# A change to a kernel

A Trainium2 kernel in raw Bass. Each change is traced through the code before it is run; then its result is given, and at the end why.

## The inputs

From the reference program:

~~~python
kernel_name = 'mk_early_fusion_d2_tok_img256_r4_63069a'
~~~

The reference program's inputs, by name, type and shape:

~~~text
x: float32 [8, 64, 64, 64]
txt: float32 [8, 128, 64]
L0_tok_Wq: float32 [64, 64]
L0_tok_bq: float32 [64]
L0_tok_Wk: float32 [64, 64]
L0_tok_bk: float32 [64]
L0_tok_Wv: float32 [64, 64]
L0_tok_bv: float32 [64]
L0_tok_Wo: float32 [64, 64]
L0_tok_bo: float32 [64]
L0_attn_Win: float32 [64, 64]
L0_attn_bin_: float32 [64]
L0_attn_Wout: float32 [64, 64]
L0_attn_bout: float32 [64]
L0_attn_A: float32 [4, 64, 64]
L0_attn_Bm: float32 [4, 64, 64]
L0_attn_Cm: float32 [4, 64, 64]
L0_attn_Dm: float32 [4, 64, 64]
L0_ffn_attention_mask: float32 [8, 1, 1, 1024]
L0_ffn_wr: float32 [64, 1]
L0_ffn_br: float32 [1]
L0_ffn_w1: float32 [64, 256]
L0_ffn_b1: float32 [256]
L0_ffn_w2: float32 [256, 64]
L0_ffn_b2: float32 [64]
L1_attn_Wq: float32 [64, 256]
L1_attn_Wk: float32 [64, 256]
L1_attn_Wv: float32 [64, 256]
L1_attn_Wo: float32 [256, 64]
L1_attn_bo: float32 [64]
L1_ffn_Wr: float32 [64, 64]
L1_ffn_br: float32 [64]
L1_ffn_W1: float32 [64, 64, 128]
L1_ffn_b1: float32 [64, 128]
L1_ffn_W2: float32 [64, 128, 64]
L1_ffn_b2: float32 [64, 64]
~~~

## The kernel

This version passes the check below. Parts that the changes do not touch are left out, as marked.

~~~python
import numpy as np
import concourse.bass as bass
from concourse import mybir
from contextlib import ExitStack
F32 = mybir.dt.float32
BF16 = mybir.dt.bfloat16
I32 = mybir.dt.int32
U32 = mybir.dt.uint32
ALU = mybir.AluOpType
ACT = mybir.ActivationFunctionType
AX = mybir.AxisListType
B, D, IMG = 8, 64, 64
GS, NH = 8, 8
WIN = (IMG // GS) ** 2
KWIN = GS * GS
TXT = 128
T = WIN + TXT
TOK = B * T
PAIRS = B // 2
CHUNKS = WIN // 2
CK = 16
L = T // CK
NPAIR = L // 2
SSM_LAYERS = 4
EPS = 1e-5
HID = 4 * D
CAP = T // 2 - 1
AH, AD = 8, 32
HALF = T // 2
TILES = TOK // HALF
UNIT = 4 * HALF
UNITS = 6 * B
E, EH = 64, 128
EW = EH + D
BLK = 64
NBLK = (2 * TOK + E * (BLK - 1)) // BLK // 8 * 8 + 8
GB = 8
GROUPS = NBLK // GB
SLOTS = NBLK * BLK
WTOK = [("ident", 128), ("tok_WqT", 128), ("tok_Wk", 128), ("tok_WvT", 128), ("tok_WoT", 128),
        ("tok_bq", 1), ("tok_bk", 1), ("tok_bv", 1), ("tok_bo", 1), ("headsel", 16), ("headsel8", 8), ("mean", 1)]
WA = [("A", 64), ("AT", 64), ("BB", 128), ("C", 64)]
WSSM = [("WinT", 128), ("bin", 64), ("WoutT", 128), ("bout", 64)] + [(f"DT{l}", 128) for l in range(SSM_LAYERS)]
WFFN = [("wr", 64), ("br", 1), ("w1", HID), ("b1", 2), ("w2", 128), ("b2", 64), ("sameb", 128), ("isck", CK)]
WEXP = [("Wo", 2 * D), ("bo", D), ("Wr", E), ("rbr", E)]
WMOE = [("b2", D), ("before_e", E), ("upto_e", E), ("iota_m", NBLK), ("steps", TOK // BLK), ("ones", 128)]
WBIT = [("before", 128), ("ones_b", 128), ("iota_e", E)]
def offsets(cols):
    at, out = 0, {}
    for name, n in cols:
        out[name] = (at, n)
        at += n
    return out, at
def build(nc, d, out, stage=9):
    with ExitStack() as ctx:
        def sb(name, shape, dt=F32):
            return ctx.enter_context(nc.sbuf_tensor(name, shape, dt))
        def sem(name):
            return ctx.enter_context(nc.semaphore(name))
        def packed(name, cols, parts=128):
            at, n = offsets(cols)
            t = sb("w_" + name, [parts, n])
            return t, (lambda key: t[:, at[key][0]:at[key][0] + at[key][1]])
        bank = [ctx.enter_context(nc.psum_tensor(f"bank{i}", [128, 512], F32)) for i in range(8)]
        img_tok = nc.dram_tensor("tokens_in", (B, T, D), F32, kind="Internal").ap()
        w_tok, wt = packed("tok", WTOK)
# ... lines 67 to 69 left out
        ident = wt("ident")
        def wa(key, l):
            at, n = offsets(WA)[0][key]
            return w_a[:, l, at:at + n]
        big = sb("big", [128, 3 * IMG * IMG])
        pixels = [big[:, IMG * IMG * u:IMG * IMG * (u + 1)] for u in range(3)]
        xw = [sb(f"windows{u}", [128, WIN, KWIN]) for u in range(2)]
        xT = [sb(f"xT{u}", [128, CHUNKS * 128]) for u in range(2)]
        q_mean = sb("q_mean", [128, PAIRS, WIN])
        heads = sb("heads", [128, 6 * 512])
        q_head = heads[:, 0:1024].rearrange("p (n j) -> p n j", j=16)
        qk_sb = heads[:, 1024:2048]
        qb_sb = sb("qb_sb", [128, 8])
        sT_sb = sb("sT_sb", [128, CHUNKS, 16])
        sc_sb = sb("sc_sb", [128, 8, 64])
# ... lines 85 to 88 left out
        cx_sb = heads[:, 2048:2560].rearrange("p (n h) -> p n h", h=8)
        vm_sb = heads[:, 2560:3072].rearrange("p (n h) -> p n h", h=8)
        ctx_sb = sb("ctx_sb", [128, WIN])
        hT_sb = sb("hT_sb", [128, WIN])
        hn_sb = sb("hn_sb", [64, PAIRS, 128])
        Z = sb("Z", [64, SSM_LAYERS, L, 65])
        pw = sb("pw", [64, 6, SSM_LAYERS, 2, 64])
        R = sb("R", [64, SSM_LAYERS, 4, L])
        KZ = sb("KZ", [128, SSM_LAYERS, 2 * L])
        WS = sb("WS", [128, SSM_LAYERS, NPAIR, 64])
# ... lines 99 to 124 left out
        XS = sb("XS", [64, 4, B, CK])
        x2 = over(0, [128, L, D])
        G = over(0, [128, 2, 2, NPAIR * 128])
# ... lines 128 to 132 left out
        earlier = sb("earlier", [128, L, T], BF16)
# ... lines 134 to 141 left out
        QT = over(3, [128, 2, 2, T])
        KT = over(3, [128, 2, 2, 4, T])
        V = over(4, [HALF, 2, 2, AH, AD + 1])
        S = over(5, [HALF, 3, UNIT])
        S_max = over(1, [HALF, 3, 4])
        PT = over(4, [HALF, 2, UNIT])
# ... lines 148 to 153 left out
        x_slots = nc.dram_tensor("x_slots", (SLOTS, D), F32, kind="Internal").ap()
        y_slots = nc.dram_tensor("y_slots", (SLOTS, D), F32, kind="Internal").ap()
# ... lines 156 to 169 left out
        OH = over(4, [128, 3, L, E], BF16)
# ... lines 171 to 181 left out
        def wb(key):
            at, n = offsets(WBIT)[0][key]
            return w_bit[:, at:at + n]
        def we(key):
            at, n = offsets(WEXP)[0][key]
            return w_exp[:, at:at + n]
        s = {n: sem(n) for n in """wssm_in txt_in consts_set dve_own cbar_ps pow_ps pow_ready z_ps z_ready mt_ps mt_ready r_ps r_ready
            xw_ready q_ready qp_ps qhead_ready qk_ps qk_ready qb_ready xT_ps xT_ready sT_ps sT_ready sc_ps centered
            exped probs pT_ps pT_ready cx_ps cx_ready v_ps ctx_ready o_ps hT_ready hn_ps hn_ready ln_centered
            ln_squared ln_var ln_rstd u_ready uT_ps uTa_ready uTb_ready lin_ps f_ps x_copied xs_ready c_ps y_ready
            gelu_ready hLb_ready wout_ps h_ready ff1_ps ff1_ready ff2_ps wexp_ready wall_ps wall_ready x3_ready xN_ps
# ... lines 193 to 202 left out
        xs = [sem(f"pixels{p}_in") for p in range(PAIRS)]
        LATE = 16 * (6 if stage >= 5 else 4)
        LEVELS = [(2, 1, 1), (4, 2, 2), (8, 4, 4), (12, 8, 4), (24, 12, 12), (48, 24, 24)]
        AT = {m: i for i, (m, _, _) in enumerate(LEVELS)}
        WROW = 2 * L
        def nat(m, l):
            return wa("A", l) if m == 1 else pw[:, AT[m], l, 0, :]
        def tra(m, l):
            return wa("AT", l) if m == 1 else pw[:, AT[m], l, 1, :]
        def flat(t):
            return t[:, :, :].rearrange("p i h -> p (i h)")
        def half_bank(t, k):
            return t[:, 0:8, :] if k == 0 else t[:, 8:L, :]
        def bank_tokens(k, two):
            n = 8 if k == 0 else L - 8
            return bank[two + k][:, 0:64 * n].rearrange("p (i h) -> p i h", h=D)
        def mt_bank(l):
            return 1 + 2 * (l % 3)
        def rows(k):
            return 8 if k == 0 else L - 8
        def unit_shape(n):
            return (4, HALF) if n % 3 == 0 else (2, T)
        def unit_of(n):
            slot = n % 6
            return 4 * (slot // 3) + (0, 0, 2)[slot % 3], int(slot % 3 > 0)
        def tokens_of(k):
            return xN[:, :, :, 4 * k:4 * k + 4].rearrange("p b k i -> p (b k) i")
        block = ctx.enter_context(nc.Block())
        @block.sync
        def _(sp):
            sp.dma_start(w_tok[:, :], d["w_tok"]).then_inc(s["first_in"], 16)
            sp.dma_start(w_a[:, :, :], d["w_a"]).then_inc(s["first_in"], 16)
            for p in range(PAIRS):
                if p >= 3:
                    sp.wait_ge(s["xw_ready"], 8 * (p - 2))
                sp.dma_start(pixels[p % 3][:, :], d["x"][2 * p:2 * p + 2].rearrange("b c w h -> (b c) (w h)"))\
                    .then_inc(xs[p], 16)
            sp.dma_start(img_tok[:, WIN:T, :], d["txt"]).then_inc(s["txt_in"], 16)
            sp.dma_start(w_ssm[:, :], d["w_ssm"]).then_inc(s["wssm_in"], 16)
            sp.dma_start(w_ffn[:, :], d["w_ffn"]).then_inc(s["ffn_in"], 16)
            sp.dma_start(earlier[:, :, :], d["earlier"]).then_inc(s["ffn_in"], 16)
            for p in range(PAIRS):
                sp.wait_ge(s["hn_ready"], p + 1)
                sp.dma_start(img_tok[2 * p:2 * p + 2, 0:WIN, :].rearrange("b n c -> n b c"),
                             hn_sb[:, p, :].rearrange("n (b c) -> n b c", b=2)).then_inc(s["res_out"], 16)
            sp.wait_ge(s["res_out"], 16 * PAIRS)
            sp.wait_ge(s["txt_in"], 16)
            sp.dma_start(flat(hL), img_tok.rearrange("b (k i) h -> (b k) (i h)", i=L)).then_inc(s["res_in"], 16)
            if stage >= 4:
# ... lines 252 to 293 left out
            if stage <= 3:
                sp.wait_ge(s["h2_ready"] if stage == 3 else s["h_ready"] if stage == 2 else s["res_in"], 1 if stage > 1 else 16)
                sp.dma_start(out.rearrange("b (k i) h -> (b k) (i h)", i=L), flat(hL)).then_inc(s["out_done"], 16)
                sp.wait_ge(s["out_done"], 16)
        @block.gpsimd
        def _(pool):
            pool.memset(zero[:, :], 0.0).then_inc(s["zero_set"], 1)
            pool.memset(pT_sb[:, :, :, :], 0.0).then_inc(s["consts_set"], 1)
            pool.memset(KZ[:, :, :], 0.0).then_inc(s["consts_set"], 1)
            pool.memset(XS[:, :, :, :], 0.0).then_inc(s["consts_set"], 1)
            pool.memset(mhalf[:, :], -0.5).then_inc(s["consts_set"], 1)
            for p in range(PAIRS):
                pool.wait_ge(xs[p], 16)
                if p >= 2:
                    pool.wait_ge(s["sT_ps"], p - 1)
                    pool.wait_ge(s["q_ready"], p - 1)
                for gw in range(8):
                    pool.tensor_copy(xw[p % 2][:, 8 * gw:8 * gw + 8, :].rearrange("p gh (r s) -> p gh r s", r=GS),
                                     pixels[p % 3][:, 512 * gw:512 * gw + 512].rearrange("p (r gh s) -> p gh r s", r=GS, gh=8))\
                        .then_inc(s["xw_ready"], 1)
            pool.wait_ge(s["consts_set"], 4)
            if stage < 2:
                return
            def inv_std(n):
                pool.wait_ge(s["ln_var"], n + 1)
                pool.tensor_tensor(rstd[:, :], ln_v[:, :], mhalf[:, 0:L], ALU.pow).then_inc(s["ln_rstd"], 1)
            inv_std(0)
            pool.wait_ge(s["ln_centered"], 1)
            pool.wait_ge(s["wssm_in"], 16)
            pool.tensor_tensor(flat(hL).rearrange("p (i h) -> p i h", h=D), hL[:, :, :],
                               ws("bout").unsqueeze(1).broadcast_to([128, L, D]), ALU.add).then_inc(s["hLb_ready"], 1)
            for n in range(1, 6):
                inv_std(n)
            if stage < 3:
                return
            inv_std(6)
            pool.wait_ge(s["x2_ready"], 1)
            pool.tensor_tensor(hs[:, :, :], hL[:, :, :], x2[:, :, :], ALU.add).then_inc(s["hx_ready"], 1)
            if stage < 4:
                return
            inv_std(7)
            pool.memset(KT[:, :, :, :, :], 0.0).then_inc(s["ones_set"], 1)
            pool.memset(V[:, :, :, :, AD:AD + 1], 1.0).then_inc(s["ones_set"], 1)
            pool.wait_ge(s["res_in"], 32)
            pool.wait_ge(s["late_in"], LATE)
            pool.tensor_tensor(hN[:, :, :], hN[:, :, :], we("bo")[0:HALF, :].unsqueeze(1).broadcast_to([HALF, TILES, D]),
                               ALU.add).then_inc(s["hb_ready"], 1)
            if stage < 5:
                return
            inv_std(8)
            pool.wait_ge(s["h3_ready"], B)
            pool.wait_ge(s["ln_rstd"], 9)
            pool.memset(xT_sb[64:65, :, :], 1.0).then_inc(s["moe_consts"], 1)
            pool.wait_ge(s["slots_zeroed"], 16)
            pool.wait_ge(s["addr_ready"], 1)
            for k in range(2):
                for i in range(L):
                    pool.indirect_dma_start(x_slots, bass.IndirectOffsetOnAxis(addr[:, k, i:i + 1], 0), x4[:, i, :], None)\
                        .then_inc(scattered[(12 * k + i) // 4], 16)
            pool.wait_ge(s["y_stored"], 1)
            for i in range(L):
                for k in range(2):
                    pool.indirect_dma_start(y_back[:, k, i, :], None, y_slots, bass.IndirectOffsetOnAxis(addr[:, k, i:i + 1], 0))\
                        .then_inc(gathered[i // 2], 16)
        @block.scalar
        def _(act):
            copy = nc.scalar.copy
            for n in range(len(LEVELS)):
                act.wait_ge(s["pow_ps"], n + 1)
                copy(pw[:, n, :, :, :].rearrange("p l a n -> p (l a n)"), bank[0][0:64, :]).then_inc(s["pow_ready"], 1)
            def x_blocks(p):
                for g in range(CHUNKS // 4):
                    act.wait_ge(s["xT_ps"], 8 * p + g + 1)
                    if p >= 2:
                        act.wait_ge(s["cx_ps"], p - 1)
                    copy(xT[p % 2][:, 512 * g:512 * g + 512], bank[g % 2][:, :]).then_inc(s["xT_ready"], 1)
            x_blocks(0)
            for p in range(PAIRS):
                act.wait_ge(s["qk_ps"], p + 1)
                if p:
                    act.wait_ge(s["sT_ps"], p)
                copy(qk_sb[:, 0:512], bank[4][:, :])
                copy(qk_sb[:, 512:1024], bank[5][:, :]).then_inc(s["qk_ready"], 1)
                if p + 1 < PAIRS:
                    x_blocks(p + 1)
                act.wait_ge(s["centered"], p + 1)
                nc.scalar.activation(pr_sb[:, :, :], sc_sb[:, :, :], ACT.Exp, scale=float(D // NH) ** -0.5)\
                    .then_inc(s["exped"], 1)
                act.wait_ge(s["cx_ps"], p + 1)
                if p:
                    act.wait_ge(s["v_ps"], p)
                for b in range(2):
                    for k in range(2):
                        last = copy(cx_sb[64 * b:64 * b + 64, 32 * k:32 * k + 32, :],
                                    bank[2 + k][64 * b:64 * b + 64, :].rearrange("p (n b h) -> p n b h", b=2, h=8)[:, :, b, :])
                last.then_inc(s["cx_ready"], 1)
                act.wait_ge(s["hn_ps"], p + 1)
                copy(hn_sb[:, p, :], bank[6][0:64, 256:384]).then_inc(s["hn_ready"], 1)
            if stage < 2:
                return
            def squares(n, src):
                act.wait_ge(s["ln_centered"], n + 1)
                nc.scalar.activation(sq[:, :, :], src, ACT.Square).then_inc(s["ln_squared"], 1)
            def u_blocks(r):
                act.wait_ge(s["uT_ps"], r + 1)
                copy(uT[:, 0:512], bank[0][:, :]).then_inc(s["uTa_ready"], 1)
# ... lines 400 to 428 left out
            def query(b):
                act.wait_ge(s["QKV_ps"], 3 * b + 1)
                nc.scalar.activation(QT[:, b % 2, :, :].rearrange("p m t -> p (m t)"), bank[0][:, 0:2 * T], ACT.Copy,
                                     scale=float(AD) ** -0.5).then_inc(s["Q_ready"], 1)
# ... lines 433 to 485 left out
        def _(dve):
            done = [0]
            def link(ins):
                done[0] += 1
                ins.then_inc(s["dve_own"], 1)
                dve.wait_ge(s["dve_own"], done[0])
# ... lines 492 to 494 left out
            for l in range(SSM_LAYERS):
                copy(Z[:, l, 0, 0:64], ident[0:64, 0:64])
            dve.wait_ge(s["cbar_ps"], 1)
            copy(Z[:, :, 0, 64], bank[7][0:64, 0:SSM_LAYERS]).then_inc(s["z_ready"], 1)
            for n, m in enumerate((1, 2, 4, 8)):
                k = min(m, L - m)
                dve.wait_ge(s["z_ps"], n + 1)
                for l in range(SSM_LAYERS):
                    ins = copy(Z[:, l, m:m + k, :], bank[1 + l][0:64, 0:65 * k].rearrange("p (j n) -> p j n", n=65))
                ins.then_inc(s["z_ready"], 1)
            dve.wait_ge(s["z_ready"], 5)
            copy(R[:, :, 0, :], Z[:, :, :, 64]).then_inc(s["r_ready"], 1)
            def mt_copies(l):
                dve.wait_ge(s["mt_ps"], l + 1)
                k = mt_bank(l)
                for half in range(2):
                    q = slice(64 * half, 64 * half + 64)
                    odd = 1 - half
                    copy(WS[q, l, 0:4, :], bank[k][q, :].rearrange("p (j a n) -> p j a n", a=2, n=64)[:, :, odd, :])
                    copy(WS[q, l, 4:6, :], bank[k + 1][q, 0:256].rearrange("p (j a n) -> p j a n", a=2, n=64)[:, :, odd, :])
                    ins = copy(KZ[q, l, L + half:2 * L - 1 + half], bank[k + 1][q, 256:256 + L - 1])
                ins.then_inc(s["mt_ready"], 1)
            dve.wait_ge(s["consts_set"], 4)
            for l in range(SSM_LAYERS):
                mt_copies(l)
            for k in range(1, 4):
                dve.wait_ge(s["r_ps"], k)
                copy(R[:, :, k, :], bank[7][0:64, 0:SSM_LAYERS * L].rearrange("p (l j) -> p l j", j=L)).then_inc(s["r_ready"], 1)
            def means(p):
                for gw in range(8):
                    dve.wait_ge(s["xw_ready"], 8 * p + gw + 1)
                    ins = red(q_mean[:, p, :].rearrange("p (g w c) -> p g c w", g=4, w=2)[:, gw // 2, 4 * (gw % 2):4 * (gw % 2) + 4, :],
                              xw[p % 2][:, 8 * gw:8 * gw + 8, :].rearrange("p (c w) k -> p c w k", w=2), AX.X, ALU.add)
                link(ins)
                ts(q_mean[:, p, :], q_mean[:, p, :], 1.0 / KWIN, None, ALU.mult).then_inc(s["q_ready"], 1)
            means(0)
            for p in range(PAIRS):
                dve.wait_ge(s["qp_ps"], p + 1)
                nc.vector.scalar_tensor_tensor(
                    q_head[:, :, :], bank[6][:, 0:WIN].unsqueeze(2).broadcast_to([128, WIN, 16]), wt("tok_bq"),
                    wt("headsel").unsqueeze(1).broadcast_to([128, WIN, 16]), ALU.add, ALU.mult).then_inc(s["qhead_ready"], 1)
                dve.wait_ge(s["qk_ps"], p + 1)
                copy(qb_sb[:, :], bank[6][:, 64:72]).then_inc(s["qb_ready"], 1)
                dve.wait_ge(s["sT_ps"], p + 1)
                for w in range(2):
                    for k in range(2):
                        ins = copy(sT_sb[64 * w:64 * w + 64, 16 * k:16 * k + 16, :],
                                   bank[2 + k][64 * w:64 * w + 64, :].rearrange("p (c w j) -> p c w j", w=2, j=16)[:, :, w, :])
                ins.then_inc(s["sT_ready"], 1)
                dve.wait_ge(s["sc_ps"], p + 1)
                dve.wait_ge(s["qb_ready"], p + 1)
                link(tt(sc_sb[:, :, :], bank[5][:, :].rearrange("p (g k) -> p g k", k=64),
                        qb_sb[:, :].unsqueeze(2).broadcast_to([128, 8, 64]), ALU.add))
                link(red(mx_sb[:, :], sc_sb[:, :, :], AX.X, ALU.max))
                tt(sc_sb[:, :, :], sc_sb[:, :, :], mx_sb[:, :].unsqueeze(2).broadcast_to([128, 8, 64]), ALU.subtract)\
                    .then_inc(s["centered"], 1)
                dve.wait_ge(s["exped"], p + 1)
                link(red(sm_sb[:, :], pr_sb[:, :, :], AX.X, ALU.add))
                link(nc.vector.reciprocal(sm_sb[:, :], sm_sb[:, :]))
                tt(pr_sb[:, :, :], pr_sb[:, :, :], sm_sb[:, :].unsqueeze(2).broadcast_to([128, 8, 64]), ALU.mult)\
                    .then_inc(s["probs"], 1)
                dve.wait_ge(s["pT_ps"], p + 1)
                if p:
                    dve.wait_ge(s["cx_ps"], p)
                for w in range(2):
                    ins = copy(pT_sb[64 * w:64 * w + 64, :, w, :],
                               bank[7][64 * w:64 * w + 64, :].rearrange("p (c j) -> p c j", j=16))
                ins.then_inc(s["pT_ready"], 1)
                if p + 1 < PAIRS:
                    means(p + 1)
                dve.wait_ge(s["v_ps"], p + 1)
                link(tt(vm_sb[:, :, :], bank[4][:, :].rearrange("p (n h) -> p n h", h=8),
                        wt("headsel8").unsqueeze(1).broadcast_to([128, WIN, 8]), ALU.mult))
                link(red(ctx_sb[:, :], vm_sb[:, :, :], AX.X, ALU.add))
                ts(ctx_sb[:, :], ctx_sb[:, :], wt("tok_bv"), None, ALU.add).then_inc(s["ctx_ready"], 1)
                dve.wait_ge(s["o_ps"], p + 1)
                link(ts(ctx_sb[:, :], bank[6][:, 128:192], wt("tok_bo"), None, ALU.add))
                order = "p (g c w) -> p g c w"
                tt(hT_sb[:, :].rearrange(order, g=4, w=2), ctx_sb[:, :].rearrange(order, g=4, w=2),
                   q_mean[:, p, :].rearrange("p (g w c) -> p g c w", g=4, w=2), ALU.add).then_inc(s["hT_ready"], 1)
            if stage < 2:
                return
            def norm(n, src, dst, then):
                link(red(ln_s[:, :], src, AX.X, ALU.add))
                link(ts(ln_m[:, :], ln_s[:, :], 1.0 / D, None, ALU.mult))
                tt(xc[:, :, :], src, ln_m[:, :].unsqueeze(2).broadcast_to([128, L, D]), ALU.subtract)\
                    .then_inc(s["ln_centered"], 1)
                dve.wait_ge(s["ln_squared"], n + 1)
                link(red(ln_q[:, :], sq[:, :, :], AX.X, ALU.add))
                ts(ln_v[:, :], ln_q[:, :], 1.0 / D, EPS, ALU.mult, ALU.add).then_inc(s["ln_var"], 1)
                dve.wait_ge(s["ln_rstd"], n + 1)
                dve.wait_ge(s["ln_centered"], n + 1)
                tt(dst, xc[:, :, :], rstd[:, :].unsqueeze(2).broadcast_to([128, L, D]), ALU.mult).then_inc(s[then], 1)
            def u_blocks(r):
                dve.wait_ge(s["uT_ps"], r + 1)
                copy(uT[:, 512:768], bank[1][:, 0:256]).then_inc(s["uTb_ready"], 1)
# ... lines 591 to 664 left out
            def value(b):
                dve.wait_ge(s["QKV_ps"], 3 * b + 3)
                copy(V[:, b % 2, :, :, 0:AD], bank[0][0:HALF, :].rearrange("p (a h d) -> p a h d", a=2, h=AH))\
                    .then_inc(s["V_ready"], 1)
# ... lines 669 to 792 left out
        def _(pe):
            def mm(out, lhsT, rhs, start=True, stop=True, **kw):
                return nc.tensor.matmul(out, lhsT, rhs, start=start, stop=stop, **kw)
            def transpose(out, in_, n):
                return nc.tensor.transpose(out, in_, ident[0:n, 0:n])
# ... lines 798 to 801 left out
            def level(n):
                m, a, b = LEVELS[n]
                if n:
                    pe.wait_ge(s["pow_ready"], n)
                for l in range(SSM_LAYERS):
                    mm(bank[0][0:64, 128 * l:128 * l + 64], tra(a, l), nat(b, l))
                    ins = mm(bank[0][0:64, 128 * l + 64:128 * l + 128], nat(b, l), tra(a, l))
                ins.then_inc(s["pow_ps"], 1)
            def extend(n):
                m = 1 << n
                k = min(m, L - m)
                pe.wait_ge(s["z_ready"], n + 1)
                for l in range(SSM_LAYERS):
                    ins = mm(bank[1 + l][0:64, 0:65 * k], nat(m, l), Z[:, l, 0:k, :])
                ins.then_inc(s["z_ps"], 1)
            for n in range(4):
                level(n)
                extend(n)
            level(4)
            pe.wait_ge(s["z_ready"], 5)
            for l in range(SSM_LAYERS):
                if l == 3:
                    pe.wait_ge(s["mt_ready"], 1)
                k = mt_bank(l)
                mm(bank[k][:, :], wa("BB", l), Z[:, l, 0:8, 0:64])
                mm(bank[k + 1][:, 0:256], wa("BB", l), Z[:, l, 8:12, 0:64])
                mm(bank[k + 1][:, 256:256 + L - 1], wa("BB", l), Z[:, l, 0:L - 1, 64]).then_inc(s["mt_ps"], 1)
            level(5)
            pe.wait_ge(s["pow_ready"], 6)
            for k in range(1, 4):
                pe.wait_ge(s["r_ready"], k)
                for l in range(SSM_LAYERS):
                    ins = mm(bank[7][0:64, L * l:L * l + L], nat(48, l), R[:, l, k - 1, :])
                ins.then_inc(s["r_ps"], 1)
            def chunk(p, c):
                return xw[p % 2][:, 2 * c:2 * c + 2, :].rearrange("p n k -> p (n k)")
            def x_blocks(p):
                for g in range(CHUNKS // 4):
                    pe.wait_ge(s["xw_ready"], 8 * p + g + 1)
                    n = 8 * p + g
                    if n >= 2:
                        pe.wait_ge(s["xT_ready"], n - 1)
                    for k in range(4):
                        ins = transpose(bank[g % 2][:, 128 * k:128 * k + 128], chunk(p, 4 * g + k), 128)
                    ins.then_inc(s["xT_ps"], 1)
            x_blocks(0)
            for p in range(PAIRS):
                pe.wait_ge(s["q_ready"], p + 1)
                if p:
                    pe.wait_ge(s["hn_ready"], p)
                    pe.wait_ge(s["hT_ready"], p)
                mm(bank[6][:, 0:WIN], wt("tok_WqT"), q_mean[:, p, :]).then_inc(s["qp_ps"], 1)
                pe.wait_ge(s["qhead_ready"], p + 1)
                if p:
                    pe.wait_ge(s["centered"], p)
                    pe.wait_ge(s["ctx_ready"], p)
                qh = q_head[:, :, :].rearrange("p n j -> p (n j)")
                mm(bank[4][:, :], wt("tok_Wk"), qh[:, 0:512])
                mm(bank[5][:, :], wt("tok_Wk"), qh[:, 512:1024])
                for g in range(4):
                    for w in range(2):
                        ins = mm(bank[6][:, 64 + 2 * g + w:65 + 2 * g + w], qh[:, 128 * (2 * g + w):128 * (2 * g + w) + 128],
                                 wt("tok_bk"))
                ins.then_inc(s["qk_ps"], 1)
                pe.wait_ge(s["qk_ready"], p + 1)
                if p:
                    pe.wait_ge(s["cx_ready"], p)
                for c in range(CHUNKS):
                    ins = mm(bank[2 + c // 16][:, 32 * (c % 16):32 * (c % 16) + 32], chunk(p, c),
                             qk_sb[:, :].rearrange("p (g w c j) -> p g c w j", g=4, w=2, c=8)[:, c // 8, c % 8])
                ins.then_inc(s["sT_ps"], 1)
                pe.wait_ge(s["sT_ready"], p + 1)
                for g in range(4):
                    ins = transpose(bank[5][:, 128 * g:128 * g + 128],
                                    sT_sb[:, 8 * g:8 * g + 8, :].rearrange("p c j -> p (c j)"), 128)
                ins.then_inc(s["sc_ps"], 1)
                if p + 1 < PAIRS:
                    x_blocks(p + 1)
                pe.wait_ge(s["probs"], p + 1)
                for g in range(4):
                    ins = transpose(bank[7][:, 128 * g:128 * g + 128],
                                    pr_sb[:, 2 * g:2 * g + 2, :].rearrange("p w k -> p (w k)"), 128)
                ins.then_inc(s["pT_ps"], 1)
                pe.wait_ge(s["pT_ready"], p + 1)
                pe.wait_ge(s["xT_ready"], 8 * (p + 1))
                for c in range(CHUNKS):
                    ins = mm(bank[2 + c // 16][:, 32 * (c % 16):32 * (c % 16) + 32],
                             xT[p % 2][:, 128 * c:128 * c + 128], pT_sb[:, c, :, :].rearrange("p w j -> p (w j)"))
                ins.then_inc(s["cx_ps"], 1)
                pe.wait_ge(s["cx_ready"], p + 1)
                mm(bank[4][:, :], wt("tok_WvT"), cx_sb[:, :, :].rearrange("p n h -> p (n h)")).then_inc(s["v_ps"], 1)
                pe.wait_ge(s["ctx_ready"], p + 1)
                mm(bank[6][:, 128:192], wt("tok_WoT"), ctx_sb[:, :]).then_inc(s["o_ps"], 1)
                pe.wait_ge(s["hT_ready"], p + 1)
                transpose(bank[6][0:64, 256:384], hT_sb[:, :], 128).then_inc(s["hn_ps"], 1)
            if stage < 2:
                return
            def u_blocks(r, src):
                for j in range(NPAIR):
                    ins = transpose(bank[j // 4][:, 128 * (j % 4):128 * (j % 4) + 128],
                                    src[:, 2 * j:2 * j + 2, :].rearrange("p i h -> p (i h)"), 128)
                ins.then_inc(s["uT_ps"], 1)
            def u(j):
                return uT[:, 128 * j:128 * j + 128]
            def project(w):
                for j in range(NPAIR):
                    ins = mm(bank[2 + j // 4][:, 128 * (j % 4):128 * (j % 4) + 128], u(j), w)
                return ins
# ... lines 910 to 912 left out
            pe.wait_ge(s["uTb_ready"], 1)
            pe.wait_ge(s["wssm_in"], 16)
            project(ws("WinT")).then_inc(s["lin_ps"], 1)
            pe.wait_ge(s["u_ready"], 2)
            u_blocks(1, hs)
            pe.wait_ge(s["mt_ready"], 4)
            pe.wait_ge(s["r_ready"], 4)
            for l in range(SSM_LAYERS):
                pe.wait_ge(s["uTa_ready"], l + 2)
                pe.wait_ge(s["uTb_ready"], l + 2)
# ... lines 923 to 984 left out
            def tokens(b):
                return xN[:, b, :, :].rearrange("p k i -> p (k i)")
# ... lines 987 to 1062 left out
            def blocks64(src, then):
                for i in range(L):
                    ins = transpose(bank[i // 4][0:64, 128 * (i % 4):128 * (i % 4) + 128], src[:, i, :], 128)
                ins.then_inc(s[then], 1)
# ... lines 1067 to 1118 left out
DEBUG_STAGE = 9
# ... lines 1120 to 1127 left out
def _diag2(m):
    out = np.zeros((128, 128), np.float32)
    out[:64, :64] = m
    out[64:, 64:] = m
    return out
def _twice(v):
    return np.concatenate([v, v], axis=0)
def _row(v, parts=128):
    return np.broadcast_to(np.reshape(v, (1, -1)), (parts, v.size))
# ... lines 1137 to 1184 left out
def kernel(**inputs):
# ... lines 1186 to 1191 left out
    for name, v in feeds.items():
        v = np.ascontiguousarray(v)
        arrays[f"in_{name}"] = v
        args[name] = nc.dram_tensor(f"in_{name}", v.shape, mybir.dt.from_np(v.dtype), kind="ExternalInput").ap()
    out = nc.dram_tensor("out_0", (B, T, D), F32, kind="ExternalOutput").ap()
# ... lines 1197 to 1200 left out
~~~

## The check

Each version is built for the chip and then run in the instruction-level simulator with its race detector on. The run must end, and the outputs must be finite and agree with the reference within bounds. A version can fail by a data race, a semaphore race, a deadlock, NaN or inf, wrong values, a read of memory that it has not written, or a refusal by the build. The simulator fills memory that was never written with NaN and refuses most reads of bytes that still belong to an earlier tile.

## Change 1, to the kernel above

~~~diff
--- before.py
+++ after.py
@@ -17,6 +17,7 @@
 T = WIN + TXT
 TOK = B * T
 PAIRS = B // 2
+POOL_ROWS = 5
 CHUNKS = WIN // 2
 CK = 16
 L = T // CK
@@ -75,6 +76,7 @@
         pixels = [big[:, IMG * IMG * u:IMG * IMG * (u + 1)] for u in range(3)]
         xw = [sb(f"windows{u}", [128, WIN, KWIN]) for u in range(2)]
         xT = [sb(f"xT{u}", [128, CHUNKS * 128]) for u in range(2)]
+        q_sum = sb("q_sum", [128, WIN])
         q_mean = sb("q_mean", [128, PAIRS, WIN])
         heads = sb("heads", [128, 6 * 512])
         q_head = heads[:, 0:1024].rearrange("p (n j) -> p n j", j=16)
@@ -185,8 +187,8 @@
         def we(key):
             at, n = offsets(WEXP)[0][key]
             return w_exp[:, at:at + n]
-        s = {n: sem(n) for n in """wssm_in txt_in consts_set dve_own cbar_ps pow_ps pow_ready z_ps z_ready mt_ps mt_ready r_ps r_ready
-            xw_ready q_ready qp_ps qhead_ready qk_ps qk_ready qb_ready xT_ps xT_ready sT_ps sT_ready sc_ps centered
+        s = {n: sem(n) for n in """wssm_in txt_in consts_set dve_own cbar_ps pow_ps pow_ready z_ps z_ready mt_ps mt_ready r_ready
+            xw_pool_ready xw_act_ready q_ready qp_ps qhead_ready qk_ps qk_ready qb_ready xT_ps xT_ready sT_ps sT_ready sc_ps centered
             exped probs pT_ps pT_ready cx_ps cx_ready v_ps ctx_ready o_ps hT_ready hn_ps hn_ready ln_centered
             ln_squared ln_var ln_rstd u_ready uT_ps uTa_ready uTb_ready lin_ps f_ps x_copied xs_ready c_ps y_ready
             gelu_ready hLb_ready wout_ps h_ready ff1_ps ff1_ready ff2_ps wexp_ready wall_ps wall_ready x3_ready xN_ps
@@ -216,8 +218,9 @@
         def bank_tokens(k, two):
             n = 8 if k == 0 else L - 8
             return bank[two + k][:, 0:64 * n].rearrange("p (i h) -> p i h", h=D)
-        def mt_bank(l):
-            return 1 + 2 * (l % 3)
+        def sort_row(copy, p, gw):
+            return copy(xw[p % 2][:, 8 * gw:8 * gw + 8, :].rearrange("p gh (r s) -> p gh r s", r=GS),
+                        pixels[p % 3][:, 512 * gw:512 * gw + 512].rearrange("p (r gh s) -> p gh r s", r=GS, gh=8))
         def rows(k):
             return 8 if k == 0 else L - 8
         def unit_shape(n):
@@ -234,7 +237,9 @@
             sp.dma_start(w_a[:, :, :], d["w_a"]).then_inc(s["first_in"], 16)
             for p in range(PAIRS):
                 if p >= 3:
-                    sp.wait_ge(s["xw_ready"], 8 * (p - 2))
+                    sp.wait_ge(s["xw_pool_ready"], POOL_ROWS * (p - 2))
+                    sp.wait_ge(s["xw_act_ready"], (8 - POOL_ROWS) * (p - 2))
+                    sp.wait_ge(s["q_ready"], p - 2)
                 sp.dma_start(pixels[p % 3][:, :], d["x"][2 * p:2 * p + 2].rearrange("b c w h -> (b c) (w h)"))\
                     .then_inc(xs[p], 16)
             sp.dma_start(img_tok[:, WIN:T, :], d["txt"]).then_inc(s["txt_in"], 16)
@@ -306,11 +311,9 @@
                 pool.wait_ge(xs[p], 16)
                 if p >= 2:
                     pool.wait_ge(s["sT_ps"], p - 1)
-                    pool.wait_ge(s["q_ready"], p - 1)
-                for gw in range(8):
-                    pool.tensor_copy(xw[p % 2][:, 8 * gw:8 * gw + 8, :].rearrange("p gh (r s) -> p gh r s", r=GS),
-                                     pixels[p % 3][:, 512 * gw:512 * gw + 512].rearrange("p (r gh s) -> p gh r s", r=GS, gh=8))\
-                        .then_inc(s["xw_ready"], 1)
+                    pool.wait_ge(s["xT_ps"], 8 * (p - 1))
+                for gw in range(POOL_ROWS):
+                    sort_row(pool.tensor_copy, p, gw).then_inc(s["xw_pool_ready"], 1)
             pool.wait_ge(s["consts_set"], 4)
             if stage < 2:
                 return
@@ -358,37 +361,67 @@
         @block.scalar
         def _(act):
             copy = nc.scalar.copy
-            for n in range(len(LEVELS)):
+            def powers(n):
                 act.wait_ge(s["pow_ps"], n + 1)
                 copy(pw[:, n, :, :, :].rearrange("p l a n -> p (l a n)"), bank[0][0:64, :]).then_inc(s["pow_ready"], 1)
-            def x_blocks(p):
-                for g in range(CHUNKS // 4):
+            def sort(p):
+                act.wait_ge(xs[p], 16)
+                if p >= 2:
+                    act.wait_ge(s["sT_ps"], p - 1)
+                    act.wait_ge(s["xT_ps"], 8 * (p - 1))
+                for gw in range(POOL_ROWS, 8):
+                    sort_row(copy, p, gw).then_inc(s["xw_act_ready"], 1)
+            def x_blocks(p, blocks):
+                if p >= 2:
+                    act.wait_ge(s["cx_ps"], p - 1)
+                for g in blocks:
                     act.wait_ge(s["xT_ps"], 8 * p + g + 1)
-                    if p >= 2:
-                        act.wait_ge(s["cx_ps"], p - 1)
                     copy(xT[p % 2][:, 512 * g:512 * g + 512], bank[g % 2][:, :]).then_inc(s["xT_ready"], 1)
-            x_blocks(0)
-            for p in range(PAIRS):
+            def keyed_queries(p):
                 act.wait_ge(s["qk_ps"], p + 1)
                 if p:
                     act.wait_ge(s["sT_ps"], p)
                 copy(qk_sb[:, 0:512], bank[4][:, :])
                 copy(qk_sb[:, 512:1024], bank[5][:, :]).then_inc(s["qk_ready"], 1)
-                if p + 1 < PAIRS:
-                    x_blocks(p + 1)
+            def exponentials(p):
                 act.wait_ge(s["centered"], p + 1)
                 nc.scalar.activation(pr_sb[:, :, :], sc_sb[:, :, :], ACT.Exp, scale=float(D // NH) ** -0.5)\
                     .then_inc(s["exped"], 1)
+            def weighted_pixels(p):
                 act.wait_ge(s["cx_ps"], p + 1)
                 if p:
                     act.wait_ge(s["v_ps"], p)
                 for b in range(2):
                     for k in range(2):
                         last = copy(cx_sb[64 * b:64 * b + 64, 32 * k:32 * k + 32, :],
-                                    bank[2 + k][64 * b:64 * b + 64, :].rearrange("p (n b h) -> p n b h", b=2, h=8)[:, :, b, :])
+                                    bank[4 + k][64 * b:64 * b + 64, :].rearrange("p (n b h) -> p n b h", b=2, h=8)[:, :, b, :])
                 last.then_inc(s["cx_ready"], 1)
+            def tokens_out(p):
                 act.wait_ge(s["hn_ps"], p + 1)
-                copy(hn_sb[:, p, :], bank[6][0:64, 256:384]).then_inc(s["hn_ready"], 1)
+                copy(hn_sb[:, p, :], bank[7][0:64, 256:384]).then_inc(s["hn_ready"], 1)
+            for n in range(4):
+                powers(n)
+            sort(0)
+            powers(4)
+            powers(5)
+            x_blocks(0, range(4))
+            keyed_queries(0)
+            sort(1)
+            x_blocks(0, range(4, 8))
+            exponentials(0)
+            for p in range(PAIRS):
+                if p + 1 < PAIRS:
+                    x_blocks(p + 1, range(4))
+                    keyed_queries(p + 1)
+                if p + 2 < PAIRS:
+                    sort(p + 2)
+                weighted_pixels(p)
+                if p:
+                    tokens_out(p - 1)
+                if p + 1 < PAIRS:
+                    x_blocks(p + 1, range(4, 8))
+                    exponentials(p + 1)
+            tokens_out(PAIRS - 1)
             if stage < 2:
                 return
             def squares(n, src):
@@ -504,55 +537,58 @@
                 ins.then_inc(s["z_ready"], 1)
             dve.wait_ge(s["z_ready"], 5)
             copy(R[:, :, 0, :], Z[:, :, :, 64]).then_inc(s["r_ready"], 1)
-            def mt_copies(l):
+            dve.wait_ge(s["consts_set"], 4)
+            def scan_matrices(l):
                 dve.wait_ge(s["mt_ps"], l + 1)
-                k = mt_bank(l)
                 for half in range(2):
                     q = slice(64 * half, 64 * half + 64)
                     odd = 1 - half
-                    copy(WS[q, l, 0:4, :], bank[k][q, :].rearrange("p (j a n) -> p j a n", a=2, n=64)[:, :, odd, :])
-                    copy(WS[q, l, 4:6, :], bank[k + 1][q, 0:256].rearrange("p (j a n) -> p j a n", a=2, n=64)[:, :, odd, :])
-                    ins = copy(KZ[q, l, L + half:2 * L - 1 + half], bank[k + 1][q, 256:256 + L - 1])
-                ins.then_inc(s["mt_ready"], 1)
-            dve.wait_ge(s["consts_set"], 4)
-            for l in range(SSM_LAYERS):
-                mt_copies(l)
-            for k in range(1, 4):
-                dve.wait_ge(s["r_ps"], k)
-                copy(R[:, :, k, :], bank[7][0:64, 0:SSM_LAYERS * L].rearrange("p (l j) -> p l j", j=L)).then_inc(s["r_ready"], 1)
-            def means(p):
-                for gw in range(8):
-                    dve.wait_ge(s["xw_ready"], 8 * p + gw + 1)
-                    ins = red(q_mean[:, p, :].rearrange("p (g w c) -> p g c w", g=4, w=2)[:, gw // 2, 4 * (gw % 2):4 * (gw % 2) + 4, :],
-                              xw[p % 2][:, 8 * gw:8 * gw + 8, :].rearrange("p (c w) k -> p c w k", w=2), AX.X, ALU.add)
+                    copy(WS[q, l, 0:4, :], bank[0][q, :].rearrange("p (j a n) -> p j a n", a=2, n=64)[:, :, odd, :])
+                    copy(WS[q, l, 4:6, :], bank[1][q, 0:256].rearrange("p (j a n) -> p j a n", a=2, n=64)[:, :, odd, :])
+                    ins = copy(KZ[q, l, L + half:2 * L - 1 + half], bank[1][q, 256:256 + L - 1])
+                if l:
+                    ins = copy(R[:, :, l, :], bank[1][0:64, 320:320 + SSM_LAYERS * L].rearrange("p (m j) -> p m j", j=L))
+                    ins.then_inc(s["r_ready"], 1)
+                else:
+                    ins.then_inc(s["mt_ready"], 1)
+            def means(p, rows):
+                dve.wait_ge(xs[p], 16)
+                for gw in rows:
+                    ins = red(q_sum[:, 8 * gw:8 * gw + 8],
+                              pixels[p % 3][:, 512 * gw:512 * gw + 512].rearrange("p (r gh s) -> p gh r s", r=GS, gh=8), AX.XY, ALU.add)
                 link(ins)
-                ts(q_mean[:, p, :], q_mean[:, p, :], 1.0 / KWIN, None, ALU.mult).then_inc(s["q_ready"], 1)
-            means(0)
-            for p in range(PAIRS):
+                if gw == 7:
+                    ts(q_mean[:, p, :].rearrange("p (g w c) -> p g c w", g=4, w=2), q_sum[:, :].rearrange("p (g c w) -> p g c w", g=4, w=2),
+                       1.0 / KWIN, None, ALU.mult).then_inc(s["q_ready"], 1)
+            def head_queries(p):
                 dve.wait_ge(s["qp_ps"], p + 1)
                 nc.vector.scalar_tensor_tensor(
                     q_head[:, :, :], bank[6][:, 0:WIN].unsqueeze(2).broadcast_to([128, WIN, 16]), wt("tok_bq"),
                     wt("headsel").unsqueeze(1).broadcast_to([128, WIN, 16]), ALU.add, ALU.mult).then_inc(s["qhead_ready"], 1)
                 dve.wait_ge(s["qk_ps"], p + 1)
                 copy(qb_sb[:, :], bank[6][:, 64:72]).then_inc(s["qb_ready"], 1)
+            def own_scores(p):
                 dve.wait_ge(s["sT_ps"], p + 1)
                 for w in range(2):
                     for k in range(2):
                         ins = copy(sT_sb[64 * w:64 * w + 64, 16 * k:16 * k + 16, :],
                                    bank[2 + k][64 * w:64 * w + 64, :].rearrange("p (c w j) -> p c w j", w=2, j=16)[:, :, w, :])
                 ins.then_inc(s["sT_ready"], 1)
+            def center(p):
                 dve.wait_ge(s["sc_ps"], p + 1)
                 dve.wait_ge(s["qb_ready"], p + 1)
-                link(tt(sc_sb[:, :, :], bank[5][:, :].rearrange("p (g k) -> p g k", k=64),
+                link(tt(sc_sb[:, :, :], bank[2][:, :].rearrange("p (g k) -> p g k", k=64),
                         qb_sb[:, :].unsqueeze(2).broadcast_to([128, 8, 64]), ALU.add))
                 link(red(mx_sb[:, :], sc_sb[:, :, :], AX.X, ALU.max))
                 tt(sc_sb[:, :, :], sc_sb[:, :, :], mx_sb[:, :].unsqueeze(2).broadcast_to([128, 8, 64]), ALU.subtract)\
                     .then_inc(s["centered"], 1)
+            def normalise(p):
                 dve.wait_ge(s["exped"], p + 1)
                 link(red(sm_sb[:, :], pr_sb[:, :, :], AX.X, ALU.add))
                 link(nc.vector.reciprocal(sm_sb[:, :], sm_sb[:, :]))
                 tt(pr_sb[:, :, :], pr_sb[:, :, :], sm_sb[:, :].unsqueeze(2).broadcast_to([128, 8, 64]), ALU.mult)\
                     .then_inc(s["probs"], 1)
+            def spread_probabilities(p):
                 dve.wait_ge(s["pT_ps"], p + 1)
                 if p:
                     dve.wait_ge(s["cx_ps"], p)
@@ -560,18 +596,45 @@
                     ins = copy(pT_sb[64 * w:64 * w + 64, :, w, :],
                                bank[7][64 * w:64 * w + 64, :].rearrange("p (c j) -> p c j", j=16))
                 ins.then_inc(s["pT_ready"], 1)
-                if p + 1 < PAIRS:
-                    means(p + 1)
+            def values(p):
                 dve.wait_ge(s["v_ps"], p + 1)
-                link(tt(vm_sb[:, :, :], bank[4][:, :].rearrange("p (n h) -> p n h", h=8),
+                link(tt(vm_sb[:, :, :], bank[3][:, :].rearrange("p (n h) -> p n h", h=8),
                         wt("headsel8").unsqueeze(1).broadcast_to([128, WIN, 8]), ALU.mult))
                 link(red(ctx_sb[:, :], vm_sb[:, :, :], AX.X, ALU.add))
                 ts(ctx_sb[:, :], ctx_sb[:, :], wt("tok_bv"), None, ALU.add).then_inc(s["ctx_ready"], 1)
+            def add_queries(p):
                 dve.wait_ge(s["o_ps"], p + 1)
-                link(ts(ctx_sb[:, :], bank[6][:, 128:192], wt("tok_bo"), None, ALU.add))
                 order = "p (g c w) -> p g c w"
-                tt(hT_sb[:, :].rearrange(order, g=4, w=2), ctx_sb[:, :].rearrange(order, g=4, w=2),
+                link(ts(hT_sb[:, :], bank[7][:, 128:192], wt("tok_bo"), None, ALU.add))
+                tt(hT_sb[:, :].rearrange(order, g=4, w=2), hT_sb[:, :].rearrange(order, g=4, w=2),
                    q_mean[:, p, :].rearrange("p (g w c) -> p g c w", g=4, w=2), ALU.add).then_inc(s["hT_ready"], 1)
+            means(0, range(8))
+            head_queries(0)
+            means(1, range(4))
+            own_scores(0)
+            center(0)
+            means(1, range(4, 8))
+            normalise(0)
+            scan_matrices(0)
+            for p in range(PAIRS):
+                if p + 1 < PAIRS:
+                    head_queries(p + 1)
+                spread_probabilities(p)
+                if p + 1 < PAIRS:
+                    own_scores(p + 1)
+                if p:
+                    add_queries(p - 1)
+                if p + 1 < PAIRS:
+                    center(p + 1)
+                    if p + 2 < PAIRS:
+                        means(p + 2, range(4))
+                    normalise(p + 1)
+                values(p)
+                if p + 1 < PAIRS:
+                    if p + 2 < PAIRS:
+                        means(p + 2, range(4, 8))
+                    scan_matrices(p + 1)
+            add_queries(PAIRS - 1)
             if stage < 2:
                 return
             def norm(n, src, dst, then):
@@ -818,43 +881,43 @@
                 level(n)
                 extend(n)
             level(4)
-            pe.wait_ge(s["z_ready"], 5)
-            for l in range(SSM_LAYERS):
-                if l == 3:
-                    pe.wait_ge(s["mt_ready"], 1)
-                k = mt_bank(l)
-                mm(bank[k][:, :], wa("BB", l), Z[:, l, 0:8, 0:64])
-                mm(bank[k + 1][:, 0:256], wa("BB", l), Z[:, l, 8:12, 0:64])
-                mm(bank[k + 1][:, 256:256 + L - 1], wa("BB", l), Z[:, l, 0:L - 1, 64]).then_inc(s["mt_ps"], 1)
             level(5)
-            pe.wait_ge(s["pow_ready"], 6)
-            for k in range(1, 4):
-                pe.wait_ge(s["r_ready"], k)
-                for l in range(SSM_LAYERS):
-                    ins = mm(bank[7][0:64, L * l:L * l + L], nat(48, l), R[:, l, k - 1, :])
-                ins.then_inc(s["r_ps"], 1)
+            def scan_matrices(l):
+                pe.wait_ge(s["xT_ready"], 8 * (l + 1))
+                mm(bank[0][:, :], wa("BB", l), Z[:, l, 0:8, 0:64])
+                mm(bank[1][:, 0:256], wa("BB", l), Z[:, l, 8:12, 0:64])
+                ins = mm(bank[1][:, 256:256 + L - 1], wa("BB", l), Z[:, l, 0:L - 1, 64])
+                if l:
+                    pe.wait_ge(s["r_ready"], l)
+                    for m in range(SSM_LAYERS):
+                        ins = mm(bank[1][0:64, 320 + L * m:320 + L * m + L], nat(48, m), R[:, m, l - 1, :])
+                ins.then_inc(s["mt_ps"], 1)
             def chunk(p, c):
                 return xw[p % 2][:, 2 * c:2 * c + 2, :].rearrange("p n k -> p (n k)")
-            def x_blocks(p):
-                for g in range(CHUNKS // 4):
-                    pe.wait_ge(s["xw_ready"], 8 * p + g + 1)
+            def x_blocks(p, blocks):
+                for g in blocks:
+                    if g < POOL_ROWS:
+                        pe.wait_ge(s["xw_pool_ready"], POOL_ROWS * p + g + 1)
+                    else:
+                        pe.wait_ge(s["xw_act_ready"], (8 - POOL_ROWS) * p + g - POOL_ROWS + 1)
                     n = 8 * p + g
                     if n >= 2:
                         pe.wait_ge(s["xT_ready"], n - 1)
+                    if p and g == 0:
+                        pe.wait_ge(s["r_ready"], p)
+                        pe.wait_ge(s["mt_ready"], 1)
                     for k in range(4):
                         ins = transpose(bank[g % 2][:, 128 * k:128 * k + 128], chunk(p, 4 * g + k), 128)
                     ins.then_inc(s["xT_ps"], 1)
-            x_blocks(0)
-            for p in range(PAIRS):
+            def project_queries(p):
                 pe.wait_ge(s["q_ready"], p + 1)
                 if p:
-                    pe.wait_ge(s["hn_ready"], p)
-                    pe.wait_ge(s["hT_ready"], p)
+                    pe.wait_ge(s["qb_ready"], p)
                 mm(bank[6][:, 0:WIN], wt("tok_WqT"), q_mean[:, p, :]).then_inc(s["qp_ps"], 1)
+            def keyed_queries(p):
                 pe.wait_ge(s["qhead_ready"], p + 1)
-                if p:
-                    pe.wait_ge(s["centered"], p)
-                    pe.wait_ge(s["ctx_ready"], p)
+                if p >= 2:
+                    pe.wait_ge(s["cx_ready"], p - 1)
                 qh = q_head[:, :, :].rearrange("p n j -> p (n j)")
                 mm(bank[4][:, :], wt("tok_Wk"), qh[:, 0:512])
                 mm(bank[5][:, :], wt("tok_Wk"), qh[:, 512:1024])
@@ -863,37 +926,79 @@
                         ins = mm(bank[6][:, 64 + 2 * g + w:65 + 2 * g + w], qh[:, 128 * (2 * g + w):128 * (2 * g + w) + 128],
                                  wt("tok_bk"))
                 ins.then_inc(s["qk_ps"], 1)
+            def scores(p):
+                pe.wait_ge(s["xw_pool_ready"], POOL_ROWS * (p + 1))
+                pe.wait_ge(s["xw_act_ready"], (8 - POOL_ROWS) * (p + 1))
                 pe.wait_ge(s["qk_ready"], p + 1)
                 if p:
-                    pe.wait_ge(s["cx_ready"], p)
+                    pe.wait_ge(s["centered"], p)
+                if p >= 2:
+                    pe.wait_ge(s["ctx_ready"], p - 1)
                 for c in range(CHUNKS):
                     ins = mm(bank[2 + c // 16][:, 32 * (c % 16):32 * (c % 16) + 32], chunk(p, c),
                              qk_sb[:, :].rearrange("p (g w c j) -> p g c w j", g=4, w=2, c=8)[:, c // 8, c % 8])
                 ins.then_inc(s["sT_ps"], 1)
+            def turn_scores(p):
                 pe.wait_ge(s["sT_ready"], p + 1)
                 for g in range(4):
-                    ins = transpose(bank[5][:, 128 * g:128 * g + 128],
+                    ins = transpose(bank[2][:, 128 * g:128 * g + 128],
                                     sT_sb[:, 8 * g:8 * g + 8, :].rearrange("p c j -> p (c j)"), 128)
                 ins.then_inc(s["sc_ps"], 1)
-                if p + 1 < PAIRS:
-                    x_blocks(p + 1)
+            def turn_probabilities(p):
                 pe.wait_ge(s["probs"], p + 1)
+                if p >= 2:
+                    pe.wait_ge(s["hn_ready"], p - 1)
                 for g in range(4):
                     ins = transpose(bank[7][:, 128 * g:128 * g + 128],
                                     pr_sb[:, 2 * g:2 * g + 2, :].rearrange("p w k -> p (w k)"), 128)
                 ins.then_inc(s["pT_ps"], 1)
+            def weighted_pixels(p):
                 pe.wait_ge(s["pT_ready"], p + 1)
                 pe.wait_ge(s["xT_ready"], 8 * (p + 1))
                 for c in range(CHUNKS):
-                    ins = mm(bank[2 + c // 16][:, 32 * (c % 16):32 * (c % 16) + 32],
+                    ins = mm(bank[4 + c // 16][:, 32 * (c % 16):32 * (c % 16) + 32],
                              xT[p % 2][:, 128 * c:128 * c + 128], pT_sb[:, c, :, :].rearrange("p w j -> p (w j)"))
                 ins.then_inc(s["cx_ps"], 1)
+            def project_values(p):
                 pe.wait_ge(s["cx_ready"], p + 1)
-                mm(bank[4][:, :], wt("tok_WvT"), cx_sb[:, :, :].rearrange("p n h -> p (n h)")).then_inc(s["v_ps"], 1)
+                mm(bank[3][:, :], wt("tok_WvT"), cx_sb[:, :, :].rearrange("p n h -> p (n h)")).then_inc(s["v_ps"], 1)
+            def project_out(p):
+                pe.wait_ge(s["pT_ready"], min(p + 2, PAIRS))
                 pe.wait_ge(s["ctx_ready"], p + 1)
-                mm(bank[6][:, 128:192], wt("tok_WoT"), ctx_sb[:, :]).then_inc(s["o_ps"], 1)
+                mm(bank[7][:, 128:192], wt("tok_WoT"), ctx_sb[:, :]).then_inc(s["o_ps"], 1)
+            def turn_tokens(p):
                 pe.wait_ge(s["hT_ready"], p + 1)
-                transpose(bank[6][0:64, 256:384], hT_sb[:, :], 128).then_inc(s["hn_ps"], 1)
+                transpose(bank[7][0:64, 256:384], hT_sb[:, :], 128).then_inc(s["hn_ps"], 1)
+            pe.wait_ge(s["pow_ready"], 6)
+            pe.wait_ge(s["z_ready"], 5)
+            x_blocks(0, range(4))
+            project_queries(0)
+            keyed_queries(0)
+            x_blocks(0, range(4, 8))
+            scores(0)
+            turn_scores(0)
+            scan_matrices(0)
+            for p in range(PAIRS):
+                if p + 1 < PAIRS:
+                    project_queries(p + 1)
+                    x_blocks(p + 1, range(4))
+                    keyed_queries(p + 1)
+                turn_probabilities(p)
+                if p + 1 < PAIRS:
+                    scores(p + 1)
+                if p:
+                    project_out(p - 1)
+                weighted_pixels(p)
+                if p:
+                    turn_tokens(p - 1)
+                if p + 1 < PAIRS:
+                    turn_scores(p + 1)
+                    x_blocks(p + 1, range(4, 8))
+                project_values(p)
+                if p + 1 < PAIRS:
+                    scan_matrices(p + 1)
+            project_out(PAIRS - 1)
+            turn_tokens(PAIRS - 1)
             if stage < 2:
                 return
             def u_blocks(r, src):
@@ -915,8 +1020,7 @@
             project(ws("WinT")).then_inc(s["lin_ps"], 1)
             pe.wait_ge(s["u_ready"], 2)
             u_blocks(1, hs)
-            pe.wait_ge(s["mt_ready"], 4)
-            pe.wait_ge(s["r_ready"], 4)
+            pe.wait_ge(s["r_ready"], SSM_LAYERS)
             for l in range(SSM_LAYERS):
                 pe.wait_ge(s["uTa_ready"], l + 2)
                 pe.wait_ge(s["uTb_ready"], l + 2)
~~~

### Trace

Step 1. The hunks, in order.
- `POOL_ROWS = 5`: window rows 0..4 go to gpsimd, 5..7 to scalar.
- New SBUF `q_sum` [128, 64] fp32, 256 bytes per partition.
- Semaphores: `r_ps` and `xw_ready` go; `xw_pool_ready` and `xw_act_ready` come.
- `mt_bank` goes; `sort_row` comes.
- sync: the pixel DMA for p=3 waits on both sort counters and on `q_ready`.
- gpsimd: rows 0..4, with waits on `sT_ps` and `xT_ps`.
- scalar: split into functions and reordered; cx now reads banks 4/5, `hn` reads bank 7.
- vector: scan copies from banks 0/1 and spread over pairs; means from pixels; scores in bank 2, values in bank 3, output in bank 7.
- tensor: the same bank moves, a software pipeline, and `r_ready` = `SSM_LAYERS` at stage 2.

Step 2. Sorting and pixels. For p=3 the DMA overwrites slot 0. It waits for `xw_pool_ready` 5, `xw_act_ready` 3 and `q_ready` 1. The means read pixels only before the `ts` that raises `q_ready`, so all three readers are covered. For p=2, `xw[0]` is rewritten after `sT_ps` 1 and `xT_ps` 8, its only two tensor readers. Closed.

Step 3. Means. Is the window order kept? The old target put window 8gw+2c'+w at g=gw//2, c=4(gw%2)+c'. `q_sum` index 16g+2c+w is exactly `(g c w)`, the view the `ts` reads. The reduce input is a partition dim plus three dims, on SBUF, which is legal. Is `q_sum` overwritten too soon? `means(1, range(4))` follows `head_queries(0)`, which waits `qp_ps` 1, and that follows `q_ready` 1. The RAW to the `ts` has `link(ins)` on the last reduce of each half. Closed.

Step 4. Banks 0/1. `level(5)` is drained by `pow_ready` 6 and the extend results by `z_ready` 5 before `x_blocks(0, ...)`. Block g belongs to row g: g=4 waits pool 5, g=5 waits act 1, g=7 waits act 3. g=6 waits `xT_ready` 5, which scalar reaches after `keyed_queries(0)` and `sort(1)`; neither depends on block 6.
`scan_matrices(0)` waits `xT_ready` 8, and `x_blocks(1)` waits `mt_ready` 1 with `r_ready` 1. For p=2 `r_ready` 2 follows vector's copies of layer 1; for p=3 it is 3. R columns 320..367 miss KZ columns 256..266. Each matmul is its own group, so the cleared bits lose nothing, since the Trainium skill's PSUM page says `first_mm` clears bits and not data. `r_ready` totals 1+3=4. Whether the omitted lines use `mt_ready`, `r_ps` or `xw_ready` is not visible.

Step 5. Banks 2/3. `scores(P)` waits `centered` P, so the turned scores in bank 2 are read, and for P>=2 `ctx_ready` P-1, so the values in bank 3 are read. `turn_scores(P)` waits `sT_ready` P+1. `project_values(p)` is queued after that wait, hence the scores of p+1 have left bank 3. No conflict here.

Step 6. Banks 4/5/6. `keyed_queries(2)` waits `cx_ready` 1, so cx of pair 0 is copied. `weighted_pixels(0)` comes after `scores(1)`, which waits `qk_ready` 2, so scalar has read the keyed queries. Bank 6: `project_queries(1)` waits `qb_ready` 1. `q_head` is rewritten only after vector has waited `qk_ps` for the previous pair. These hold for the last pair too.

Step 7. Does the pipeline stall? In trip p=0, vector runs head 1, spread 0, own scores 1, center 1, means 2, normalise 1, values 0. Normalise 1 needs `exped` 2. Scalar reaches it after `weighted_pixels(0)` (`cx_ps` 1) and blocks 4..7 of pair 1. Tensor issues `scores(1)`, `weighted_pixels(0)`, `turn_scores(1)` and those blocks before `project_values(0)`. No item waits on vector's values 0. In the last trip `project_out(2)` needs `pT_ready` min(4,4)=4, given by spread 3, which precedes add 2. No cycle appears.

Step 8. Bank 7. It carries turned probabilities, `project_out` at 128:192 and `turn_tokens` at [0:64, 256:384]. Readers are vector and, for the tokens, scalar. In trip 2, `turn_probabilities(2)` waits `hn_ready` 1, so tokens 0 are out; in trip 3 it waits `hn_ready` 2, so tokens 1 are out. What guards tokens 2? `turn_tokens(2)` is issued in trip 3, after that wait. The next writers are the two calls after the loop.
- `project_out(3)` waits `pT_ready` 4 and `ctx_ready` 4.
- `turn_tokens(3)` waits `hT_ready` 4.

Neither names `hn_ready` 3.

Step 9. Is it ordered indirectly? Walking back: `hT_ready` 4 needs `o_ps` 4, from `project_out(3)`; that needs `ctx_ready` 4; that needs `v_ps` 4; that needs `cx_ready` 4. Scalar raises `cx_ready` 4 in `weighted_pixels(3)`. In scalar's loop `weighted_pixels(p)` stands before `tokens_out(p - 1)`, so `tokens_out(2)`, which reads `bank[7][0:64, 256:384]`, comes after the increment on which the chain rests.
Other counters of trip 3: `probs` and `exped` 4 come from the end of scalar's trip 2, earlier still. Sync waits `hn_ready` 3, but tensor waits on nothing that follows sync there. The chain therefore never contains the end of the read.
`turn_tokens(3)` writes the very bytes that `tokens_out(2)` reads. Before it, `project_out(3)` writes bank 7 over all partitions while the read of partitions 0..63 may be running; the PSUM page of the Trainium skill counts a same-bank, same-quadrant pair of engines as a collision even in disjoint columns. The former code waited `hn_ready` p before bank 6 was reused; the new drain after the loop has no such wait.

Step 10. The rest. `hT_sb` is rewritten for pair 3 after `o_ps` 4, which tensor raises after `turn_tokens(2)` has read it. `ctx_sb` is rewritten by values p after `o_ps` of p-1. `pr_sb` is rewritten after `centered`, behind `sc_ps`, behind the turned probabilities. `xT` and `pT_sb` have their `cx_ps` waits. All hold.

Step 11. In time, scalar's read of tokens 2 would likely end well before vector finishes values 3, so the numbers might be right. A race detector that goes by ordering should still report the missing edge on bank 7. It is the only fault found, and it exists on every schedule. The forecast is a data race between scalar's `tokens_out(2)` and tensor's `project_out(3)` or `turn_tokens(3)`.

Verdict before the run: it fails with a data race (chance of passing: 8 in 100).

### Result

The version failed with a data race.

~~~text
PsumBankConflict: PSUM bank conflict (core 0): PE WRITE(bank7) and the earlier Activation READ(bank7) both use PSUM bank 7, partitions 0-31, and nothing orders them: the earlier instruction is Activation instruction #81 and engine PE is only synchronized with Activation instructions through #80.
Prior Instruction I-518 : ACT TensorCopy wait:S[hn_ps]>=3 out=[dt.float32@hn_sb_set+256:[[512, 64], [1, 128]]] in=[dt.float32@bank7_set+256:[[512, 64], [1, 128]]]  update:S[hn_ready]++1
Current Instruction I-2815 :  PE Matmult wait:S[ctx_ready]>=4 out=[dt.float32@bank7_set+128:[[512, 128], [1, 64]]] in=[dt.float32@ctx_sb_set:[[64, 128], [1, 64]], dt.float32@w_tok_set+512:[[669, 128], [1, 128]]] start_tensor_calc=True stop_tensor_calc=True tile_size=(128, 128) tile_position=(0, 0)  update:S[o_ps]++1
~~~

## Trying a fix

Steps 8 and 9 found this. I-518, waiting `hn_ps` 3, is `tokens_out(2)`; I-2815, waiting `ctx_ready` 4 and raising `o_ps`, is `project_out(3)`. The repair can supply `hn_ready` 3 before that matmul, the earlier of the two unguarded writers; `turn_tokens(3)` follows it in queue order.

~~~diff
--- before.py
+++ after.py
@@ -964,4 +964,6 @@
                 mm(bank[3][:, :], wt("tok_WvT"), cx_sb[:, :, :].rearrange("p n h -> p (n h)")).then_inc(s["v_ps"], 1)
             def project_out(p):
+                if p:
+                    pe.wait_ge(s["hn_ready"], p)
                 pe.wait_ge(s["pT_ready"], min(p + 2, PAIRS))
                 pe.wait_ge(s["ctx_ready"], p + 1)
~~~

Before `project_out(3)` tensor now waits `hn_ready` 3, so `tokens_out(2)` has finished. For p=1 and p=2 the counts 1 and 2 were already awaited by `turn_probabilities(2)` and `turn_probabilities(3)`. No cycle arises: `tokens_out(2)` needs `cx_ps` 4 and `hn_ps` 3, both raised before the final wait. What remains is a second fault hidden behind the first, likely only in later stages or left-out lines; the other bank reuses recount as ordered. Chance of passing: 88 in 100.

The patched version passed the check.

The pass confirms that waiting `hn_ready` 3 before `project_out(3)` closes the reported conflict; the patched version was not run on a chip. The patch cures the fault. The waits for p=1 and p=2 repeat what `turn_probabilities(2)` and `turn_probabilities(3)` already require. It rules out the overlap of `tokens_out(2)` with the writes of `project_out(3)` and `turn_tokens(3)`, which is the conflict itself. One `hn_ready` wait just before `project_out(PAIRS - 1)` could serve instead.

## Why change 1 failed

The deciding rule, from the PSUM page of the Trainium skill, is that accesses of two engines to one bank and quadrant need an order between them, even at disjoint columns. Before the change, `pe.wait_ge(s["hn_ready"], p)` stood ahead of the next pair's first write to bank 6, and no drain followed the loop.

On a chip, overlap would raise `PSUM_COLLISION` and spoil the read. But `turn_tokens(2)` is issued before `project_values(3)`, and vector's work on pair 3 lies between, so overlap is unlikely; not run.

The trace in hindsight. Step 9 decided it: it placed the end of scalar's chain before `tokens_out(2)`. Step 8 had picked out the two calls after the loop. The result settles the choice left open in step 11: the reported writer is `project_out(3)`, met before `turn_tokens(3)`. Step 4 left the later uses of `mt_ready`, `r_ps` and `xw_ready` open, since those lines are left out; the pass of the patched version shows no fault there. Step 11's remark that scalar's read would likely end in time was not tested.

To carry over. When a loop is software-pipelined and its last calls are drained after it, check each PSUM bank reuse in the drain for the wait that a loop call supplied. Follow the semaphore chain to see whether it reaches the reader's own increment, or one on a later compute instruction of that in-order engine, or only an earlier one.
